# A change to a kernel

A Trainium2 kernel in raw Bass. Each change is traced through the code before it is run; then its result is given, and at the end why.

## The inputs

From the reference program:

~~~python
kernel_name = 'mk_adaln_d2_jaxref_r8_ace0a3'
~~~

The reference program's inputs, by name, type and shape:

~~~text
L0_attn_x: float32 [1, 1024, 512]
L0_attn_A_log: float32 [512, 16]
L0_attn_D: float32 [512]
L0_attn_x_proj_w: float32 [48, 512]
L0_attn_dt_proj_w: float32 [512, 16]
L0_attn_dt_proj_b: float32 [512]
L0_ffn_base_W: float32 [512, 512]
L0_ffn_base_b: float32 [512]
L0_ffn_router_W: float32 [15, 512]
L0_ffn_router_b: float32 [15]
L0_ffn_A: float32 [8, 16, 512]
L0_ffn_B: float32 [8, 512, 16]
L0_ffn_expert_map: int32 [15]
L0_c: float32 [1, 512]
L0_wmod: float32 [512, 3072]
L1_attn_w_attn: float32 [512, 1536]
L1_attn_b_attn: float32 [1536]
L1_attn_w_proj: float32 [512, 512]
L1_attn_b_proj: float32 [512]
L1_ffn_w_gate: float32 [1376, 512]
L1_ffn_w_up: float32 [1376, 512]
L1_ffn_w_down: float32 [512, 1376]
L1_c: float32 [1, 512]
L1_wmod: float32 [512, 3072]
~~~

## The kernel

This version passes the check below. Parts that the changes do not touch are left out, as marked.

~~~python
import math
from contextlib import ExitStack
import numpy as np
import concourse.bass as bass
from concourse import mybir
SQRT_HALF = 0.5 ** 0.5
P = 128
T, D = 1024, 512
NT, DC = T // P, D // P
HALF = 512
NS, RANK = 16, 16
E, R, NR = 8, 16, 15
NH, HD = 32, 16
GH = 4
NG = NH // GH
INTER = 1376
IC = (INTER + P - 1) // P
EPS = 1e-5
QK_ORDER = ((0, 0), (4, 0), (1, 0), (0, 1), (4, 1), (5, 0), (1, 1), (5, 1),
            (2, 0), (6, 0), (3, 0), (7, 0), (2, 1), (6, 1), (3, 1), (7, 1))
S_QK = 9
QK_FIRST = 2
LEAD = 12
MAGIC = 12582912.0
LOW = -3e38
TERMS = ((0, 0), (1, 0), (2, 0), (0, 1), (1, 1), (0, 2))
ATT_R = 3
ATT_A = 24
ATT_W = len(TERMS) + 1
ATT_K = HD * ATT_W
ATT_S = HD * len(TERMS) + ATT_A
ATT_ALL = ATT_S + ATT_R
LOADS = 2 * len(TERMS) + 2
# ... lines 34 to 37 left out
ALU = mybir.AluOpType
ACT = mybir.ActivationFunctionType
AX = mybir.AxisListType.X
UNITS = (
# ... lines 42 to 46 left out
    ((2, 512, 512, 0),),
    ((3, 512, 512, 0),),
    ((4, 512, 512, 0),),
    ((5, 640, 384, 0), (7, 896, 128, 384)),
)
NU = len(UNITS)
FU = NU * GH
U_A = 3
SUNITS = tuple(u for i in range(NT) for u in
               [(None, i, kb) for kb in range(i // 4 * 4, i + 1)] + [(j, i, 0) for j in range(GH) if i >= 4])
SU = len(SUNITS)
assert SU == FU
S_ALL = NG * SU
S_PRO = SU + LEAD
T_AT = 4
S_RING, S_POS, T_POS = [], [], []
# ... lines 63 to 69 left out
C_BANK, B_BANK, DA_BANK = 4, 5, 6
def program(nc, a, out):
    ctx = ExitStack()
    with ctx:
        KB = 1024
        base = 16512
        def at(name, kb, shape, dt=F32, off=0):
            return nc.alloc_sbuf_tensor_at(name, shape, dt, offset=base + int(kb * KB) + off)
        x_tok = at("x_tok", 0, [P, NT, D])
# ... lines 79 to 83 left out
        def tiny(name, shape, dt=F32):
            n = int(np.prod(shape[1:])) * (2 if dt == BF16 else 4)
            t = nc.alloc_sbuf_tensor_at(name, shape, dt, offset=base + small[0])
            small[0] += (n + 31) // 32 * 32
            assert small[0] <= 30 * KB
            return t
        identf = tiny("identf", [P, P])
        identb = tiny("identb", [P, P], BF16)
# ... lines 92 to 106 left out
        bqk = tiny("bqk", [P, 8])
        state = tiny("state", [P, DC * NS])
        wrk = at("wrk", 30, [P, 512])
        F_AT, H_AT, WP_AT, G_AT = 32, 80, 96, 104
# ... lines 111 to 113 left out
        OT = at("OT", F_AT + 43, [P, T])
        hT = at("hT", H_AT, [P, DC, T])
        AO = at("AO", H_AT, [P, NT, D])
# ... lines 117 to 126 left out
        RG = G_AT + 72
# ... lines 128 to 161 left out
        V = at("V", G_AT + 70, [P, NT, NH, 32])
        prob = at("prob", G_AT, [P, 4, GH, HALF])
        stack = [at("stack0", G_AT + 54, [P, 2, GH, T], BF16), at("stack1", F_AT + 22, [P, 2, GH, T], BF16),
                 at("stack2", G_AT + 32, [P, 2, GH, T], BF16)]
        negm = at("negm", G_AT + 102, [P, P], BF16)
        mrow = at("mrow", 30, [P, NT, GH, NT])
        rr = at("rr", 31, [P, GH * NT])
        rd = at("rd", 31, [GH * NT, P], off=128)
        r3 = at("r3", G_AT + 53, [GH * NT, 3, P], BF16)
        negT = at("negT", 31, [P, P], BF16, off=768)
        rec = at("rec", 31, [P, 2, 4, GH], off=640)
        AOT = at("AOT", G_AT + 54, [P, DC, T])
# ... lines 174 to 183 left out
        ps = ctx.enter_context(nc.psum_tensor("ps", [P, 8, HALF], F32))
        parts_dram = nc.dram_tensor("parts_dram", (3, 2 * D, T), BF16, kind="Internal").ap()
        sems = {}
        def sem(name):
            if name not in sems:
                sems[name] = ctx.enter_context(nc.semaphore(name))
            return sems[name]
        for n in ("in_c in_x0 in_x1 in_wb in_w1 in_id in_misc in_l0 in_lf in_attn in_proj in_gate in_up in_down wd_p0 wd_p1 wd_p2 wd_r0 wd_r1 in_att "
                  "c_exp c_silu nm cent mod_acc mod_mm mod_ev mod_ga mod_ab mod_gs negA setup "
                  "ln_ve ln_rstd ln_norm ln_tr ln_hT "
                  "xp_mm xp_in bc_part bc_sub xp_bc dt_mm sp_a sp_x sp_rd sp_e sp_w sp_ln sp_z sp_u sp_w1 sp_g sp_cl sp_pu dg "
                  "b_mm c_mm c_evac b_evac da_done dbx_done dbx3_done scan_done st_done hc_done sum_done ym yt "
                  "x0 ar_mm r_soft r_exp hw_done hw_tr hw_evac f0_mm f0_y x1 x1pre bias0 "
                  "qk_mm qk_evac qk_split v_mm v_done "
                  "s_mm m_done r_part rec_done r_rdy rt_mm rt_evac st_mm exp_done pv_done ot_evac ot_tr ao_done v_ones "
                  "neg_mm neg_done aot_tr aot_evac pj_mm pj_y x2 x2pre bias1 "
                  "g_mm f_exp f_sgn f_y0 f_out dn_mm dn_y0 dn_sgn dn_y dn_done out_dma dchain pchain achain").split():
            sem(n)
        in_wa = [sem(f"in_wa{k}") for k in range(DC)]
        qk_wr = [sem(f"qk_wr{i}") for i in range(3)]
        stk = [sem(f"stk{i}") for i in range(3)]
        rrow = [sem(f"rrow{i}") for i in range(3)]
        S = sems
        block = ctx.enter_context(nc.Block())
        def half(h):
            return slice(h * HALF, (h + 1) * HALF)
        def tile(t):
            return slice(t * P, (t + 1) * P)
        def s_early(i):
            return 0 if i < S_QK else (3 * (i - S_QK) + 4) // 2
        def s_steps(t, k):
            early = s_early(15)
            return early + (S_PRO - early) * (t * DC + k + 1) // (NT * DC)
        def qk_bank(i):
            return i if i < 4 else 4 + i % 4
        def ln_bank(l, h):
            return 4 * (1 - h) if l == 0 else 4 * h
        def pj_bank(t):
            return (0, 1, 2, 6, 4, 5, 7, 6)[t]
        N_ALL = 2 * NS
        def dbx_count(n, c):
            return n * DC + c + 1 if n < NS else NS * DC + (n - NS) * (DC - 1) + c + 1
        def prep_act(n):
            return range(4 * (n - 1), min(4 * n, 7 * DC)) if 1 <= n < NS else range(0)
        PREP = ((0, 0), (0, 1), (1, 0), (2, 0), (3, 0), (0, 2), (1, 1), (2, 1), (3, 1), (0, 3), (1, 2), (2, 2), (3, 2),
                (1, 3), (2, 3), (3, 3))
        CLAMP = {4: 0, 5: 1, 8: 2, 11: 3}
        def prep_pool(n):
            return PREP[16 * (n - 3) // 12:16 * (n - 2) // 12] if 3 <= n < NS - 1 else ()
        SLOTS = {}
# ... lines 234 to 242 left out
        MODS = [m_ for m_ in sorted(SLOTS) if SLOTS[m_][0] != "y"]
        MOD_NO = {m_: i_ for i_, m_ in enumerate(MODS)}
        MM_L0, MM_ALL, EV_ALL = 9, 1 + len(MODS), 2 + len(MODS)
        AR_BANK = (0, 1, 4, 5)
        F0_BANK = (2, 3, 6, 7, 4, 5, 6, 7)
        def M_of(i):
            return min(P, INTER - (i % IC) * P)
        @block.sync
        def _(sp):
            def load(dst, src, s):
                sp.dma_start(dst, src).then_inc(s, 16)
# ... lines 254 to 284 left out
            def load_rows(s):
                for j in range(GH):
                    load(stack[s][ATT_W - 1:ATT_K:ATT_W, 0, j, :].bitcast(U16), a["qconst"][0:HD], S["in_att"])
                    load(stack[s][ATT_K:ATT_S, 0, j, :].bitcast(U16), a["qconst"][HD:ATT_A], S["in_att"])
                    load(stack[s][ATT_S:ATT_ALL, 1, j, :].bitcast(U16), a["kones"], S["in_att"])
# ... lines 290 to 294 left out
            def load_stack(g):
                def rows(part, first):
                    at_ = first + g * GH * HD
                    return parts_dram[part, at_:at_ + GH * HD, :].rearrange("(d h) t -> d (h t)", h=GH)
                for n, (qp, kp) in enumerate(TERMS):
                    load(stack[g % 3][n:ATT_K:ATT_W, 0, :, :], rows(qp, 0), stk[g % 3])
                    load(stack[g % 3][n:ATT_K:ATT_W, 1, :, :], rows(kp, D), stk[g % 3])
                load(stack[g % 3][ATT_W - 1:ATT_K:ATT_W, 1, :, :].bitcast(U16), a["alibi"][g][0:HD], stk[g % 3])
                load(stack[g % 3][ATT_K:ATT_S, 1, :, :].bitcast(U16), a["alibi"][g][HD:ATT_A], stk[g % 3])
# ... lines 304 to 315 left out
            def load_shift(g):
                sp.wait_ge(S["rt_evac"], g + 1)
                for r in range(3):
                    load(stack[g % 3][ATT_S + r:ATT_S + r + 1, 0, :, :]
                         .rearrange("o h (i c) -> o (h i) c", c=P), r3[:, r, :], rrow[g % 3])
# ... lines 321 to 340 left out
        def _(pool):
            n = [0]
            def link(ins):
                n[0] += 1
                ins.then_inc(S["pchain"], 1)
                pool.wait_ge(S["pchain"], n[0])
# ... lines 347 to 349 left out
            def ln_rstd(l, h):
                pool.wait_ge(S["ln_ve"], 2 * l + h + 1)
                pool.tensor_tensor(rstd[:, 4 * h:4 * h + 4], veps[:, 4 * h:4 * h + 4], mhalf[:, 0:4], ALU.pow) \
                    .then_inc(S["ln_rstd"], 1)
            def pre_add(l, s, row):
                for t in range(NT):
                    pool.wait_ge(S["ln_norm"], NT * l + t + 1)
                    pool.tensor_tensor(x_tok[:, t, :], x_tok[:, t, :], row, ALU.add).then_inc(S[s], 1)
            ln_rstd(0, 0)
            ln_rstd(0, 1)
            def prepare(step, c):
# ... lines 361 to 368 left out
                elif step == 2:
                    pool.wait_ge(S["pchain"], n[0])
                    pool.tensor_tensor(dt, dt, lg, ALU.add).then_inc(S["pchain"], 1)
                    n[0] += 1
                else:
                    pool.wait_ge(S["pchain"], n[0])
                    pool.tensor_tensor(uT[:, c, half(1)], dt, hT[:, c, half(1)], ALU.mult).then_inc(S["sp_pu"], 1)
            def driven(m):
                pool.wait_ge(S["b_evac"], m - NS + 1)
                pool.tensor_tensor(dB3[m % 2], uT[:, DC - 1, half(1)], B_sb[:], ALU.mult).then_inc(S["dbx3_done"], 1)
# ... lines 379 to 401 left out
            ln_rstd(2, 0)
            ln_rstd(2, 1)
            pool.wait_ge(S["bias1"], 16 * 2 + 1)
            pre_add(2, "x2pre", bpc[:])
            pool.wait_ge(S["ln_tr"], 3 * NT)
            pool.memset(V[:, :, :, HD:32], 1.0).then_inc(S["v_ones"], 1)
            ln_rstd(3, 0)
            ln_rstd(3, 1)
            for i in range(IC + 1):
                for part, k in ((0, i), (1, i - 1)):
                    if 0 <= k < IC:
                        M = M_of(k)
                        pool.wait_ge(S[f"wd_p{part}"], k + 1)
# ... lines 415 to 417 left out
        def _(act):
            n = [0]
            def link(ins):
                n[0] += 1
                ins.then_inc(S["achain"], 1)
                act.wait_ge(S["achain"], n[0])
            A_ = act.activation
            act.preload_act_table_set("natural_log_exp_and_others")
            act.wait_ge(S["in_c"], 16)
            A_(ce[:], cc[:], ACT.Exp, scale=-1.0).then_inc(S["c_exp"], 1)
            def ln_out(l, layer, jshift, jscale, halves=(0, 1)):
                for h in halves:
                    act.wait_ge(S["ln_tr"], NT * l + 4 * h + 4)
                    if h == 0 and l:
                        act.wait_ge(S["mod_ev"], EV_ALL)
                    for c in range(DC):
                        A_(hT[:, c, half(h)], ps[:, ln_bank(l, h) + c, :], ACT.Identity,
                           scale=modc[:, layer, jscale, c:c + 1], bias=modc[:, layer, jshift, c:c + 1]) \
                            .then_inc(S["ln_hT"], 1)
# ... lines 437 to 442 left out
            for t in range(1, 4):
                act.wait_ge(S["cent"], t)
                A_(xn0[:, t, :], xn0[:, t, :], ACT.Copy, scale=rstd[:, t:t + 1]).then_inc(S["ln_norm"], 1)
            act.wait_ge(S["in_misc"], 16 * 5)
            A_(nA[:], nA[:], ACT.Exp).then_inc(S["negA"], 1)
            for c in range(DC):
                A_(dgD[:, c, :], identf[:], ACT.Copy, scale=Dp[:, c:c + 1]).then_inc(S["dg"], 1)
            act.wait_ge(S["mod_mm"], 1)
            A_(modc[:, 0, 0, :], ps[:, 0, 0:DC], ACT.Copy).then_inc(S["mod_ev"], 1)
# ... lines 452 to 454 left out
            def bc_part(h, part):
                if part:
                    act.wait_ge(S["bc_sub"], 2 * h + part)
                else:
                    act.wait_ge(S["xp_in"], h + 1)
                A_(BCs[32 * part:32 * part + 32, half(h)], ps[32:64, 0, :], ACT.Copy, scale=-1.0) \
                    .then_inc(S["xp_bc" if part == 2 else "bc_part"], 1)
            def magnitude(c):
                act.wait_ge(S["dt_mm"], c + 1)
                A_(sp_log[:, c, :], ps[:, 4 + c, :], ACT.Abs).then_inc(S["sp_a"], 1)
            def soft(c):
                act.wait_ge(S["sp_a"], c + 1)
                A_(sp_exp[:, c, :], sp_log[:, c, :], ACT.Exp, scale=-1.0).then_inc(S["sp_x"], 1)
                act.wait_ge(S["sp_x"], c + 1)
                A_(uT[:, c, half(0)], sp_exp[:, c, :], ACT.Square, scale=SQRT_HALF).then_inc(S["sp_e"], 1)
                act.wait_ge(S["sp_w"], c + 1)
                A_(sp_log[:, c, :], sp_w[:, c, :], ACT.Ln).then_inc(S["sp_ln"], 1)
# ... lines 472 to 482 left out
            def z_out(c):
                act.wait_ge(S["dt_mm"], DC + (c if c else DC))
                A_(dtT[:, c, half(1)], ps[:, c, :], ACT.Copy).then_inc(S["sp_z"], 1)
            def keep_states(m, c):
                act.wait_ge(S["scan_done"], m * DC + c + 2)
                at_ = state[:].rearrange("p (c s) -> p c s", s=NS)
                A_(at_[:, c:c + 2, m:m + 1], hs[:, c:c + 2, HALF - 1:HALF], ACT.Copy).then_inc(S["st_done"], 2)
# ... lines 490 to 556 left out
            def copy_b(m):
                act.wait_ge(S["b_mm"], m + 1)
                if m > NS:
                    act.wait_ge(S["dbx3_done"], m - NS)
                A_(B_sb[:], ps[:, B_BANK, :], ACT.Copy).then_inc(S["b_evac"], 1)
            def copy_c(m):
                act.wait_ge(S["c_mm"], m + 1)
                if m >= 2:
                    act.wait_ge(S["hc_done"], (m - 1) * DC)
                A_(C_sb[:, m % 2, :], ps[:, C_BANK, :], ACT.Copy).then_inc(S["c_evac"], 1)
            def y_out(h, c):
                act.wait_ge(S["sum_done"], (NS * h + NS - 1) * DC + c + 1)
                A_(dtT[:, c, half(h)], ps[:, c, :], ACT.Copy).then_inc(S["ym"], 1)
            for m in range(N_ALL):
# ... lines 571 to 588 left out
                if NS < m <= NS + DC:
                    c = m - NS - 1
                    act.wait_ge(S["mod_ga"], 1)
                    A_(dgA[:, c, :], identf[:], ACT.Copy, scale=modc[:, 0, 2, c:c + 1]).then_inc(S["dg"], 1)
            for c in range(DC):
                y_out(1, c)
            ln_out(1, 0, 3, 4)
            act.wait_ge(S["r_soft"], 1)
            A_(prb[:], lgt[:], ACT.Exp).then_inc(S["r_exp"], 1)
            for b in range(2):
                act.wait_ge(S["hw_tr"], 4 * b + 4)
                A_(hwT[:, half(b)], ps[:, b, :], ACT.Copy).then_inc(S["hw_evac"], 1)
            ln_out(2, 1, 0, 1, (0,))
            for i in range(16):
                if i == QK_FIRST:
                    ln_out(2, 1, 0, 1, (1,))
                act.wait_ge(S["qk_mm"], i + 1)
                if i >= 2:
                    act.wait_ge(S["qk_split"], i - 1)
                ob = QK_ORDER[i][0]
                A_(qkf[:, i % 2, :], ps[:, qk_bank(i), :], ACT.Identity, bias=bqk[:, ob:ob + 1],
                   scale=1.0 / HD if ob < DC else 1.0).then_inc(S["qk_evac"], 1)
            def evacuate(g, b):
                act.wait_ge(S["pv_done"], g * NU + (U_A + 1 if b == 0 else NU))
                if g:
                    act.wait_ge(S["ot_tr"], 2 * (g - 1) + b + 1)
                A_(OT[:, half(b)], ps[:, 6 + b, :], ACT.Copy).then_inc(S["ot_evac"], 1)
            for F in range(NG * FU):
                g, f = F // FU, F % FU
                u, j = F // GH, F % GH
                act.wait_ge(S["st_mm"], F + 1)
                if j == 0 and u >= 4:
                    act.wait_ge(S["pv_done"], u - 3)
                A_(prob[:, u % 4, j, :], ps[:, 3 + F % 3, :], ACT.Exp).then_inc(S["exp_done"], 1)
                if g and f == 4:
                    evacuate(g - 1, 1)
                if f == 20:
                    evacuate(g, 0)
            evacuate(NG - 1, 1)
            ln_out(3, 1, 3, 4, (0,))
            for i in range(2 * IC):
                if i == 1:
                    ln_out(3, 1, 3, 4, (1,))
                ib, s = i % IC, i % 2
                M = min(P, INTER - ib * P)
# ... lines 634 to 645 left out
                link(A_(f_e[0:M, s, :], f_e[0:M, s, :], ACT.Ln, bias=1.0))
                A_(f_e[0:M, s, :], f_e[0:M, s, :], ACT.Exp, scale=-1.0).then_inc(S["f_exp"], 1)
                act.wait_ge(S["f_y0"], i + 1)
                if i >= 2:
# ... lines 650 to 657 left out
        def _(pe):
            mm = pe.matmul
            def ln_transpose(l, h):
                for t in range(4 * h, 4 * h + 4):
                    pe.wait_ge(S["ln_norm"], NT * l + t + 1)
                    for c in range(DC):
                        ins = pe.transpose(ps[:, ln_bank(l, h) + c, (t % 4) * P:(t % 4 + 1) * P],
                                           (xn0[:, t, c * P:(c + 1) * P] if l == 0 else
                                            xn8[:, t, c * P:(c + 1) * P] if l == 1 else
                                            xn2[:, t, c * P:(c + 1) * P] if l == 2 else
                                            xn[:, t % 2, c * P:(c + 1) * P]), identf[:])
                    ins.then_inc(S["ln_tr"], 1)
            def mod_cols(cols, bank):
                for j in cols:
                    for c in range(DC):
                        ins = mm(ps[:, bank, j * DC + c:j * DC + c + 1], wmod[:, 0, j * D + c * P:j * D + (c + 1) * P],
                           ones[:, 0:1], start=True, stop=True)
                return ins
            def busy(count, bank):
                flat = ones[:].bitcast(BF16)
                for _i in range(count):
                    mm(ps[:, bank, 0:2 * P], flat[:, 0:P], flat, start=True, stop=True)
# ... lines 680 to 688 left out
            def x_proj(h):
                for kk in range(DC):
                    pe.wait_ge(S["ln_hT"], 4 * h + kk + 1)
                    ins = mm(ps[0:64, 0, :], xpw[:, kk, :], hT[:, kk, half(h)], start=(kk == 0), stop=(kk == DC - 1))
                ins.then_inc(S["xp_mm"], 1)
            def dt_proj(h, c):
                mm(ps[:, 4 * (1 - h) + c, :], dtw[:, c * P:(c + 1) * P], dtin[:], start=True, stop=True) \
                    .then_inc(S["dt_mm"], 1)
            def bc_rest(h, part):
                rows = slice(32 * part, 32 * part + 32)
                pe.wait_ge(S["bc_part"], 2 * h + part + 1)
                mm(ps[32:64, 0, :], identb[rows, rows], BCs[rows, half(h)], start=False, stop=True, skip_group_check=True) \
                    .then_inc(S["bc_sub"], 1)
            def slot_read(m):
                if m in SLOTS:
                    if SLOTS[m][0] == "y":
                        pe.wait_ge(S["x0"], SLOTS[m][3] + 1)
                    else:
                        pe.wait_ge(S["mod_ev"], 3 + MOD_NO[m])
# ... lines 708 to 720 left out
            def broadcast_c(m):
                h, s = m // NS, m % NS
                if m:
                    pe.wait_ge(S["c_evac"], m)
                if m <= NS:
                    slot_read(m - 1)
                elif m - 2 >= NS:
                    slot_read(m - 2)
                mm(ps[:, C_BANK, :], sel[:, s + NS:s + NS + 1].to_broadcast([96, P]), BCs[:, half(h)],
                   start=True, stop=True).then_inc(S["c_mm"], 1)
            def broadcast(m):
                broadcast_b(m)
                broadcast_c(m)
# ... lines 734 to 776 left out
            def y_start(h, c):
                if h:
                    pe.wait_ge(S["ym"], c + 1)
                mm(ps[:, c, :], dgD[:, c, :], hT[:, c, half(h)], start=True, stop=False, skip_group_check=True)
            def turn(c):
                pe.wait_ge(S["ym"], DC + c + 1)
                for t in range(4, NT):
                    ins = mm(ps[:, t, c * P:(c + 1) * P], dtT[:, c, tile(t)], dgA[:, c, :], start=True, stop=True)
                    if c == DC - 1:
                        ins.then_inc(S["yt"], 1)
# ... lines 787 to 825 left out
            def router(h):
                for t in range(4 * h, 4 * h + 4):
                    for k in range(DC):
                        if t == 4 * h:
                            pe.wait_ge(S["ln_hT"], 9 + 4 * h + k)
                        ins = mm(ps[:, AR_BANK[t // 2], (t % 2) * 256:(t % 2) * 256 + E * R + NR], hT[:, k, tile(t)],
                                 war[:, k, :], start=(k == 0), stop=(k == DC - 1))
                    ins.then_inc(S["ar_mm"], 1)
            def base_out(t):
                for k in range(DC):
                    mm(ps[:, F0_BANK[t], :], hT[:, k, tile(t)], wbase[:, k, :], start=(k == 0), stop=False)
            def lora_out(t):
                mm(ps[:, F0_BANK[t], :], hwT[:, tile(t)], wlb[:], start=False, stop=True).then_inc(S["f0_mm"], 1)
            ln_transpose(1, 0)
            pe.wait_ge(S["in_lf"], 48)
# ... lines 841 to 861 left out
            def ring_free(pos):
                if pos >= 3:
                    what, k = S_RING[pos - 3]
                    if what == "S":
                        pe.wait_ge(S["m_done"], k + 1)
                    else:
                        pe.wait_ge(S["rt_evac"], k + 1)
            def shift_transpose(g):
                ring_free(T_POS[g])
                pe.wait_ge(S["r_rdy"], g + 1)
                pe.transpose(ps[0:GH * NT, T_POS[g] % 3, 0:P], rr[:], identf[:]).then_inc(S["rt_mm"], 1)
            def scores(n):
                g, (j, i, kb) = n // SU, SUNITS[n % SU]
                if n % SU == T_AT and g:
                    shift_transpose(g - 1)
                if n % SU == 0:
                    pe.wait_ge(stk[g % 3], 16 * LOADS * (g // 3 + 1))
                    if g == 2:
                        pe.wait_ge(S["in_att"], 16 * (1 + 3 * 3 * GH))
                ring_free(S_POS[n])
                bank = S_POS[n] % 3
                qk = stack[g % 3]
                if j is None:
                    for j_ in range(GH):
                        ins = mm(ps[:, bank, tile(j_)], qk[0:ATT_S, 0, j_, tile(i)], qk[0:ATT_S, 1, j_, tile(kb)],
                                 start=True, stop=True)
                else:
                    ins = mm(ps[:, bank, :], qk[0:ATT_S, 0, j, tile(i)], qk[0:ATT_S, 1, j, 0:HALF], start=True, stop=True)
                ins.then_inc(S["s_mm"], 1)
            def transposed_scores(F):
                g, u, j = F // FU, F // GH % NU, F % GH
                if F % FU == 0:
                    pe.wait_ge(rrow[g % 3], 16 * 3 * (g // 3 + 1))
                if F >= 3:
                    pe.wait_ge(S["exp_done"], F - 2)
                bank = 3 + F % 3
                qk = stack[g % 3]
                for kb, q0, w, col in UNITS[u]:
                    diag = q0 == kb * P
                    ins = mm(ps[:, bank, col:col + w], qk[0:ATT_ALL, 1, j, tile(kb)], qk[0:ATT_ALL, 0, j, q0:q0 + w],
                             start=True, stop=not diag)
                    if diag:
                        ins = mm(ps[:, bank, col:col + P], identb[:], negm[:], start=False, stop=True)
                ins.then_inc(S["st_mm"], 1)
            def weighted_values(U, piece):
                g, u = U // NU, U % NU
                if piece == 0:
                    if u == 0 and g:
                        pe.wait_ge(S["ao_done"], 2 * g - 1)
                    if u == 2 and g:
                        pe.wait_ge(S["ao_done"], 2 * g)
                    pe.wait_ge(S["exp_done"], GH * (U + 1))
                kb, q0, w, col = UNITS[u][piece]
                b = q0 // HALF
                for j in range(GH):
                    ins = mm(ps[32 * j:32 * j + 32, 6 + b, q0 % HALF:q0 % HALF + w],
                             V[:, kb, g * GH + j, :], prob[:, U % 4, j, col:col + w],
                             start=(kb == 0), stop=(u == NU - 1 or (u == U_A and b == 0)), skip_group_check=True)
                if piece == len(UNITS[u]) - 1:
                    ins.then_inc(S["pv_done"], 1)
            def back(g, b):
                pe.wait_ge(S["ot_evac"], 2 * g + b + 1)
                for t in range(4):
                    ins = pe.transpose(ps[:, 6 + b, tile(t)], OT[:, (4 * b + t) * P:(4 * b + t + 1) * P], identf[:])
                ins.then_inc(S["ot_tr"], 1)
            pe.wait_ge(S["in_attn"], 16)
            n = 0
            for i, (ob, h) in enumerate(QK_ORDER):
# ... lines 930 to 933 left out
                if i >= 8:
                    pe.wait_ge(S["qk_evac"], i - 3)
                for k in range(DC):
                    ins = mm(ps[:, qk_bank(i), :], wattn[:, k, ob * P:(ob + 1) * P], hT[:, k, half(h)],
                             start=(k == 0), stop=(k == DC - 1))
                ins.then_inc(S["qk_mm"], 1)
                while n < s_early(i):
                    if n == 0:
                        pe.wait_ge(S["in_att"], 16 * (1 + 2 * 3 * GH))
                        mm(ps[:, 2, 0:P], negm[:], identb[:], start=True, stop=True).then_inc(S["neg_mm"], 1)
                    if n == 2:
                        pe.wait_ge(S["neg_done"], 1)
                    scores(n)
                    n += 1
            for t in range(NT):
                if t < 4:
                    pe.wait_ge(S["qk_evac"], 13 + t)
                else:
                    pe.wait_ge(S["v_done"], t - 3)
# ... lines 953 to 962 left out
            AO_SETS = ((0, 0), (0, 1), (0, 2), (1, 0), (1, 1), (1, 2), (0, 3), (1, 3))
            def turn(n, bank):
                h, c = AO_SETS[n]
                for t in range(4 * h, 4 * h + 4):
                    ins = pe.transpose(ps[:, bank, tile(t % 4)], AO[:, t, c * P:(c + 1) * P], identf[:])
                ins.then_inc(S["aot_tr"], 1)
            def project(t, k):
                pe.wait_ge(S["aot_evac"], AO_SETS.index((t // 4, k)) + 1)
                ins = mm(ps[:, pj_bank(t), :], AOT[:, k, tile(t)], wproj[:, k, :], start=(k == 0), stop=(k == DC - 1),
                         skip_group_check=True)
                if k == DC - 1:
                    ins.then_inc(S["pj_mm"], 1)
            def last_group(f):
                if f == 2:
                    pe.wait_ge(S["m_done"], S_ALL)
                    pe.wait_ge(S["rt_evac"], NG)
                    pe.wait_ge(S["ao_done"], 2 * (NG - 2))
                if 2 <= f < 5:
                    turn(f - 2, f - 2)
                if 6 <= f < 9:
                    pe.wait_ge(S["aot_evac"], f - 5)
                    turn(f - 3, f - 6)
                if f == 11:
                    pe.wait_ge(S["in_proj"], 16)
                if 11 <= f < 20:
                    t, k = (f - 11) // 3, (f - 11) % 3
                    if k == 0:
                        pe.wait_ge(S["aot_evac"], 4 + t)
                    project(t, k)
                if f == 22:
                    back(NG - 1, 0)
                if f == 25:
                    pe.wait_ge(S["ao_done"], 2 * NG - 1)
                    turn(6, 6)
                if 28 <= f < 31:
                    project(f - 28, 3)
                if 31 <= f < 35:
                    project(3, f - 31)
            for F in range(NG * FU):
                g, f = F // FU, F % FU
                U, j = F // GH - 1, F % GH
                if F + S_PRO < S_ALL:
                    scores(F + S_PRO)
                if F + S_PRO == S_ALL + T_AT:
                    shift_transpose(NG - 1)
                transposed_scores(F)
                if U >= 0 and 0 <= j - 2 < len(UNITS[U % NU]):
                    weighted_values(U, j - 2)
                if g and f == 8:
                    back(g - 1, 1)
                if f == 24 and g < NG - 1:
                    back(g, 0)
                if g == NG - 1:
                    last_group(f)
            for piece in range(len(UNITS[NU - 1])):
                weighted_values(NG * NU - 1, piece)
            for k in range(3):
                project(4, k)
            back(NG - 1, 1)
            for k in range(3):
                project(5, k)
            pe.wait_ge(S["ao_done"], 2 * NG)
            turn(7, 3)
            project(4, 3)
            project(5, 3)
            ln_transpose(3, 0)
            for k in range(DC):
                project(6, k)
            pe.wait_ge(S["pj_y"], 4)
            for k in range(DC):
                project(7, k)
            pe.wait_ge(S["in_gate"], 16)
            pe.wait_ge(S["in_up"], 16)
            for i in range(2 * IC):
                if i == 1:
                    pe.wait_ge(S["pj_y"], NT)
                    ln_transpose(3, 1)
                h, ib, s = i // IC, i % IC, i % 2
                M = M_of(i)
# ... lines 1042 to 1050 left out
            for t in range(NT):
# ... lines 1052 to 1054 left out
                for k in range(IC):
                    M = M_of(k)
# ... lines 1057 to 1061 left out
        def _(v):
            n = [0]
            def link(ins):
                n[0] += 1
                ins.then_inc(S["dchain"], 1)
                v.wait_ge(S["dchain"], n[0])
            ts, tt, stt = v.tensor_scalar, v.tensor_tensor, v.scalar_tensor_tensor
            def ln_stats(tiles):
                for t in tiles:
                    v.bn_stats(stats[:, t, :], x_tok[:, t, :]).then_inc(S["dchain"], 1)
                    n[0] += 1
            def ln_var(h):
                v.wait_ge(S["dchain"], n[0])
                for t in range(4 * h, 4 * h + 4):
                    v.bn_aggr(mv[:, t, :], stats[:, t, :]).then_inc(S["dchain"], 1)
                    n[0] += 1
                v.wait_ge(S["dchain"], n[0])
                ts(veps[:, 4 * h:4 * h + 4], mv[:, 4 * h:4 * h + 4, 1], EPS, None, ALU.add).then_inc(S["ln_ve"], 1)
            def ln_norm(l, h, part=(0, 4)):
                v.wait_ge(S["ln_rstd"], 2 * l + h + 1)
                for t in range(4 * h + part[0], 4 * h + part[1]):
                    if l == 3:
                        v.wait_ge(S["ln_tr"], NT * l + t - 1)
                    ts(xn0[:, t, :] if l == 0 else xn8[:, t, :] if l == 1 else xn2[:, t, :] if l == 2 else xn[:, t % 2, :],
                       x_tok[:, t, :], mv[:, t, 0:1], rstd[:, t:t + 1], ALU.subtract, ALU.mult) \
                        .then_inc(S["ln_norm"], 1)
            def gate(dst, src, tmp):
                link(ts(tmp, src, 0.0, 2.0, ALU.is_ge, ALU.mult))
                link(stt(dst, tmp, 1.0, src, ALU.subtract, ALU.mult))
                link(ts(dst, dst, 0.25, None, ALU.max))
                link(stt(dst, tmp, 1.0, dst, ALU.subtract, ALU.mult))
# ... lines 1093 to 1099 left out
            ln_var(0)
            ts(nmean[:], mv[:, 0:4, 0], -1.0, None, ALU.mult).then_inc(S["nm"], 1)
            v.wait_ge(in_wa[0], 16)
            v.wait_ge(S["c_silu"], 1)
# ... lines 1104 to 1115 left out
            ln_norm(0, 1)
            v.wait_ge(S["xp_mm"], 1)
            v.wait_ge(S["setup"], 2)
            v.tensor_copy(dtin[0:RANK, :], ps[0:RANK, 0, :]).then_inc(S["xp_in"], 1)
            v.wait_ge(S["negA"], 1)
            v.wait_ge(S["in_misc"], 16 * 5)
            ts(bqk[:, 0:4], bqk[:, 0:4], 1.0 / HD, None, ALU.mult).then_inc(S["negA"], 1)
            ts(nA[:], nA[:], -1.0, None, ALU.mult).then_inc(S["negA"], 1)
            def chain(ins):
                n[0] += 1
                ins.then_inc(S["dchain"], 1)
                return n[0]
            def excess(b):
                v.wait_ge(S["sp_w"], b + 1)
                v.wait_ge(S["sp_ln"], b + 1)
                return chain(stt(sp_log[:, b, :], sp_w[:, b, :], 1.0, sp_log[:, b, :], ALU.subtract, ALU.subtract))
            def plus(c):
                v.wait_ge(S["sp_x"], c + 1)
                ts(sp_w[:, c, :], sp_exp[:, c, :], 1.0, None, ALU.add).then_inc(S["sp_w"], 1)
            plus(0)
            for c in range(DC):
# ... lines 1137 to 1144 left out
                link(tt(lg, e, lg, ALU.subtract))
                stt(dt, ps[:, 4 + c, :], 0.0, lg, ALU.max, ALU.add).then_inc(S["sp_rd"], 1)
                if c == 0:
                    plus(2)
# ... lines 1149 to 1231 left out
            for t in range(NT):
                v.max(top[:, t, :], prb[:, t, :]).then_inc(S["dchain"], 1)
                n[0] += 1
            for t in range(NT):
# ... lines 1236 to 1256 left out
            gate(gb1[:], gb1[:], wrk[:])
            def gated(mmsem, ysem, xsem, presem, bank, g, start=0, end=NT, norm=None):
                for t in range(start, end + 2):
                    if t < end:
                        v.wait_ge(S[mmsem], t + 1)
                        if t >= 2:
                            v.wait_ge(S[xsem], t - 1)
                        tt(yst[:, t % 2, :], ps[:, bank(t), :], g[:], ALU.mult).then_inc(S[ysem], 1)
                    if start + 1 <= t <= end:
                        v.wait_ge(S[ysem], t)
                        v.wait_ge(S[presem], t)
                        tt(x_tok[:, t - 1, :], x_tok[:, t - 1, :], yst[:, (t - 1) % 2, :], ALU.add) \
                            .then_inc(S[xsem], 1)
                    if t >= start + 2:
                        v.wait_ge(S[xsem], t - 1)
                        ln_stats((t - 2,))
                        if t - 2 in (NT // 2 - 1, NT - 1):
                            ln_var((t - 2) // 4)
                            if t - 2 < NT // 2 and norm is not None:
                                ln_norm(norm, 0)
            gated("f0_mm", "f0_y", "x1", "x1pre", lambda t: F0_BANK[t], gb0, norm=2)
            ln_norm(2, 1)
            link(v.memset(mrow[:], LOW))
            def value(t):
                v.wait_ge(S["v_mm"], t + 1)
                tt(V[:, t, :, 0:HD], ps[:, 4 + t % 4, :].rearrange("p (h d) -> p h d", d=HD),
                   vbc[:].rearrange("p (h d) -> p h d", d=HD), ALU.add).then_inc(S["v_done"], 1)
            def maximum(n):
                j, i, kb = SUNITS[n % SU]
                bank = S_POS[n] % 3
                if n % SU == 0 and n:
                    v.wait_ge(S["r_rdy"], n // SU)
                if n == 0:
                    v.wait_ge(S["neg_mm"], 1)
                    v.tensor_copy(negT[:], ps[:, 2, 0:P]).then_inc(S["neg_done"], 1)
                    v.wait_ge(S["neg_done"], 1)
                v.wait_ge(S["s_mm"], n + 1)
                if kb == i:
                    for j_ in range(GH):
                        ins = v.tensor_tensor_reduce(ps[:, bank, tile(j_)], ps[:, bank, tile(j_)], negT[:], 1.0, LOW,
                                                     ALU.add, ALU.max, mrow[:, kb, j_, i:i + 1])
                    ins.then_inc(S["m_done"], 1)
                elif j is None:
                    v.reduce_max(mrow[:, kb, :, i], ps[:, bank, :].rearrange("p (j c) -> p j c", c=P), AX) \
                        .then_inc(S["m_done"], 1)
                else:
                    v.reduce_max(mrow[:, 0, j, i:i + 1], ps[:, bank, :], AX).then_inc(S["m_done"], 1)
                g = n // SU
                if n % SU == SU - 1:
                    v.wait_ge(S["m_done"], n + 1)
                    if g:
                        v.wait_ge(S["rt_mm"], g)
                    v.tensor_reduce(rr[:], mrow[:].rearrange("p k j i -> p (j i) k"), AX, ALU.max, negate=True) \
                        .then_inc(S["r_rdy"], 1)
                if g and n % SU == T_AT - 1:
                    split_shift(g - 1)
            def split_shift(g):
                v.wait_ge(S["rt_mm"], g + 1)
                if g:
                    v.wait_ge(rrow[(g - 1) % 3], 16 * 3 * ((g - 1) // 3 + 1))
                pr = ps[0:GH * NT, T_POS[g] % 3, 0:P]
                v.tensor_copy(r3[:, 0, :], pr).then_inc(S["r_part"], 1)
                v.wait_ge(S["r_part"], g * 3 + 1)
                tt(rd[:], pr, r3[:, 0, :], ALU.subtract).then_inc(S["r_part"], 1)
                v.wait_ge(S["r_part"], g * 3 + 2)
                v.tensor_copy(r3[:, 1, :], rd[:]).then_inc(S["r_part"], 1)
                v.wait_ge(S["r_part"], g * 3 + 3)
                tt(r3[:, 2, :], rd[:], r3[:, 1, :], ALU.subtract).then_inc(S["rt_evac"], 1)
            def turned(n, bank):
                h, c = ((0, 0), (0, 1), (0, 2), (1, 0), (1, 1), (1, 2), (0, 3), (1, 3))[n]
                v.wait_ge(S["aot_tr"], n + 1)
                v.tensor_copy(AOT[:, c, half(h)], ps[:, bank, :]).then_inc(S["aot_evac"], 1)
            def normalise(g, b):
                v.wait_ge(S["ot_tr"], g * 2 + (b + 1))
                o = ps[:, 6 + b, :].rearrange("p (t j d) -> p t j d", t=4, d=32)
                v.reciprocal(rec[:, b, :, :], o[:, :, :, HD]).then_inc(S["rec_done"], 1)
                v.wait_ge(S["rec_done"], g * 2 + (b + 1))
                tt(AO[:, 4 * b:4 * b + 4, g * (GH * HD):(g + 1) * (GH * HD)].rearrange("p t (j d) -> p t j d", d=HD),
                   o[:, :, :, 0:HD], rec[:, b, :, :].unsqueeze(3).to_broadcast([P, 4, GH, HD]), ALU.mult) \
                    .then_inc(S["ao_done"], 1)
            n_ = 0
            for i in range(16):
                s, s3 = i % 2, i % 3
                v.wait_ge(S["qk_evac"], i + 1)
                if i >= 3:
                    v.wait_ge(qk_wr[s3], 16 * (i // 3))
# ... lines 1343 to 1346 left out
                while n_ < s_early(i):
                    maximum(n_)
                    n_ += 1
            v.wait_ge(S["bias1"], 32)
            tt(bpc[:], bpc[:], ga1[:], ALU.mult).then_inc(S["bias1"], 1)
            for t in range(NT):
                while n_ < s_steps(t, 0):
# ... lines 1354 to 1361 left out
            for F in range(NG * FU):
                g, f = F // FU, F % FU
                if F + S_PRO < S_ALL:
                    maximum(F + S_PRO)
                if F + S_PRO == S_ALL + T_AT:
                    split_shift(NG - 1)
                if g and f == 11:
                    normalise(g - 1, 1)
                if f == 27 and g < NG - 1:
                    normalise(g, 0)
                if F == FU * (NG - 1) + 8:
                    for n_ in range(6):
                        turned(n_, n_ % 3)
            normalise(NG - 1, 0)
            turned(6, 6)
# ... lines 1377 to 1382 left out
            def trunc(y, s, M, sgn_sem, sgn_count, dst):
                link(ts(f_a[0:M, s, :].bitcast(I32), y.bitcast(I32), 0x7FFFFFFF, None, ALU.bitwise_and))
                link(ts(f_m[0:M, s, :], f_a[0:M, s, :], MAGIC, None, ALU.add))
                link(stt(f_a[0:M, s, :], f_m[0:M, s, :], MAGIC, f_a[0:M, s, :], ALU.subtract, ALU.subtract))
                link(stt(f_m[0:M, s, :], f_a[0:M, s, :], 0.0, f_m[0:M, s, :], ALU.is_gt, ALU.subtract))
                v.wait_ge(sgn_sem, sgn_count)
                return stt(dst, f_m[0:M, s, :], MAGIC, f_s[0:M, s, :], ALU.add, ALU.mult)
            for i in range(2 * IC):
                h, ib, s = i // IC, i % IC, i % 2
                M = M_of(i)
# ... lines 1393 to 1396 left out
                link(tt(f_y[0:M, s, :], f_r[0:M, s, :], ps[0:M, 2 * s + 1, :], ALU.mult))
                ts(f_y[0:M, s, :], f_y[0:M, s, :], -128.0, 127.0, ALU.max, ALU.min).then_inc(S["f_y0"], 1)
                v.wait_ge(S["f_y0"], i + 1)
                trunc(f_y[0:M, s, :], s, M, S["f_sgn"], i + 1, inter[0:M, ib, half(h)]).then_inc(S["f_out"], 1)
            for t in range(NT):
                s = t % 2
                v.wait_ge(S["dn_mm"], t + 1)
                link(ts(f_y[:, s, :], ps[:, 4 + t % 4, :], -128.0, -128.0, ALU.mult, ALU.max))
                ts(f_y[:, s, :], f_y[:, s, :], 127.0, None, ALU.min).then_inc(S["dn_y0"], 1)
                v.wait_ge(S["dn_y0"], t + 1)
                link(trunc(f_y[:, s, :], s, P, S["dn_sgn"], t + 1, f_r[:, s, :]))
# ... lines 1408 to 1410 left out
def bf16_bits(x):
    b = np.ascontiguousarray(x, dtype=np.float32).view(np.uint32)
    return ((b + 0x7FFF + ((b >> 16) & 1)) >> 16).astype(np.uint16)
def bf16_value(b):
    return (b.astype(np.uint32) << 16).view(np.float32)
def alibi_slopes():
    cp2 = 2 ** math.floor(math.log2(NH))
    b = 2 ** (-2 ** (-(math.log2(cp2) - 3)))
    return (b ** np.arange(1, cp2 + 1, dtype=np.float32)).astype(np.float32)
def constants():
    def three(x):
        h = bf16_bits(x)
        m = bf16_bits(x - bf16_value(h))
        return h, m, bf16_bits(x - bf16_value(h) - bf16_value(m))
    sl = alibi_slopes()
    p = np.arange(P)
    j = np.arange(T)
    qconst = np.zeros((ATT_A, T), np.float32)
    alibi = np.zeros((NG, GH, ATT_A, T), np.uint16)
    for b in range(NT):
        qconst[3 * b:3 * b + 3, b * P:(b + 1) * P] = 1.0
        for n, part in enumerate(three(sl[:, None] * (j - (b * P + 64)).astype(np.float32)[None, :])):
            alibi[:, :, 3 * b + n, :] = part.reshape(NG, GH, T)
    return {
        "ident": np.eye(P, dtype=np.float32), "identb": bf16_bits(np.eye(P)),
        "sel": bf16_bits(-np.tile(np.eye(2 * NS), (3, 1))),
        "negm": bf16_bits(np.where(p[:, None] > p[None, :], -1e38, 0.0)),
        "qconst": bf16_bits(qconst), "kones": bf16_bits(np.ones((ATT_R, T))), "alibi": np.ascontiguousarray(alibi.transpose(0, 2, 1, 3)),
        "eidx": np.tile(np.arange(E, dtype=np.float32)[None, :, None], (P, 1, NR)),
    }
def kernel(**inp):
    from concourse import bacc
    from concourse.bass_utils import run_bass_kernel_spmd
# ... lines 1444 to 1453 left out
    arrays = dict(
# ... lines 1455 to 1458 left out
        D=cols(g["L0_attn_D"]),
# ... lines 1460 to 1470 left out
    aps = {k: nc.dram_tensor(f"in_{k}", x.shape, mybir.dt.from_np(x.dtype), kind="ExternalInput").ap()
           for k, x in arrays.items()}
    out = nc.dram_tensor("out_x", (T, D), F32, kind="ExternalOutput").ap()
# ... lines 1474 to 1477 left out
~~~

## The check

Each version is built for the chip and then run in the instruction-level simulator with its race detector on. The run must end, and the outputs must be finite and agree with the reference within bounds. A version can fail by a data race, a semaphore race, a deadlock, NaN or inf, wrong values, a read of memory that it has not written, or a refusal by the build. The simulator fills memory that was never written with NaN and refuses most reads of bytes that still belong to an earlier tile.

## Change 1, to the kernel above

~~~diff
--- before.py
+++ after.py
@@ -21,6 +21,7 @@
 S_QK = 9
 QK_FIRST = 2
 LEAD = 12
+PV_LAG = 7
 MAGIC = 12582912.0
 LOW = -3e38
 TERMS = ((0, 0), (1, 0), (2, 0), (0, 1), (1, 1), (0, 2))
@@ -50,6 +51,7 @@
     ((5, 640, 384, 0), (7, 896, 128, 384)),
 )
 NU = len(UNITS)
+DIAG = tuple([col // P for kb, q0, w, col in pieces if q0 == kb * P] for pieces in UNITS)
 FU = NU * GH
 U_A = 3
 SUNITS = tuple(u for i in range(NT) for u in
@@ -196,7 +198,7 @@
                   "x0 ar_mm r_soft r_exp hw_done hw_tr hw_evac f0_mm f0_y x1 x1pre bias0 "
                   "qk_mm qk_evac qk_split v_mm v_done "
                   "s_mm m_done r_part rec_done r_rdy rt_mm rt_evac st_mm exp_done pv_done ot_evac ot_tr ao_done v_ones "
-                  "neg_mm neg_done aot_tr aot_evac pj_mm pj_y x2 x2pre bias1 "
+                  "neg_mm neg_done masked aot_tr aot_evac pj_mm pj_y x2 x2pre bias1 "
                   "g_mm f_exp f_sgn f_y0 f_out dn_mm dn_y0 dn_sgn dn_y dn_done out_dma dchain pchain achain").split():
             sem(n)
         in_wa = [sem(f"in_wa{k}") for k in range(DC)]
@@ -405,6 +407,14 @@
             pre_add(2, "x2pre", bpc[:])
             pool.wait_ge(S["ln_tr"], 3 * NT)
             pool.memset(V[:, :, :, HD:32], 1.0).then_inc(S["v_ones"], 1)
+            for F in range(NG * FU):
+                U, j = F // GH, F % GH
+                on = DIAG[U % NU]
+                if on:
+                    pool.wait_ge(S["exp_done"], F + 1)
+                    w = prob[:, U % 4, j, :].rearrange("p (n c) -> p n c", c=P)[:, on[0]:on[-1] + 1:max(1, on[-1] - on[0]), :]
+                    pool.affine_select(w, w, [[0, len(on)], [1, P]], ALU.is_ge, 0.0, base=0, channel_multiplier=-1) \
+                        .then_inc(S["masked"], 1)
             ln_rstd(3, 0)
             ln_rstd(3, 1)
             for i in range(IC + 1):
@@ -620,9 +630,9 @@
                 if j == 0 and u >= 4:
                     act.wait_ge(S["pv_done"], u - 3)
                 A_(prob[:, u % 4, j, :], ps[:, 3 + F % 3, :], ACT.Exp).then_inc(S["exp_done"], 1)
-                if g and f == 4:
+                if g and f == 5:
                     evacuate(g - 1, 1)
-                if f == 20:
+                if f == 21:
                     evacuate(g, 0)
             evacuate(NG - 1, 1)
             ln_out(3, 1, 3, 4, (0,))
@@ -897,11 +907,8 @@
                 bank = 3 + F % 3
                 qk = stack[g % 3]
                 for kb, q0, w, col in UNITS[u]:
-                    diag = q0 == kb * P
                     ins = mm(ps[:, bank, col:col + w], qk[0:ATT_ALL, 1, j, tile(kb)], qk[0:ATT_ALL, 0, j, q0:q0 + w],
-                             start=True, stop=not diag)
-                    if diag:
-                        ins = mm(ps[:, bank, col:col + P], identb[:], negm[:], start=False, stop=True)
+                             start=True, stop=True)
                 ins.then_inc(S["st_mm"], 1)
             def weighted_values(U, piece):
                 g, u = U // NU, U % NU
@@ -911,6 +918,8 @@
                     if u == 2 and g:
                         pe.wait_ge(S["ao_done"], 2 * g)
                     pe.wait_ge(S["exp_done"], GH * (U + 1))
+                    if DIAG[u]:
+                        pe.wait_ge(S["masked"], GH * (g * sum(map(bool, DIAG)) + sum(map(bool, DIAG[0:u + 1]))))
                 kb, q0, w, col = UNITS[u][piece]
                 b = q0 // HALF
                 for j in range(GH):
@@ -989,9 +998,9 @@
                     if k == 0:
                         pe.wait_ge(S["aot_evac"], 4 + t)
                     project(t, k)
-                if f == 22:
+                if f == 23:
                     back(NG - 1, 0)
-                if f == 25:
+                if f == 26:
                     pe.wait_ge(S["ao_done"], 2 * NG - 1)
                     turn(6, 6)
                 if 28 <= f < 31:
@@ -1000,17 +1009,17 @@
                     project(3, f - 31)
             for F in range(NG * FU):
                 g, f = F // FU, F % FU
-                U, j = F // GH - 1, F % GH
+                U, piece = (F - PV_LAG) // GH, (F - PV_LAG) % GH
                 if F + S_PRO < S_ALL:
                     scores(F + S_PRO)
                 if F + S_PRO == S_ALL + T_AT:
                     shift_transpose(NG - 1)
                 transposed_scores(F)
-                if U >= 0 and 0 <= j - 2 < len(UNITS[U % NU]):
-                    weighted_values(U, j - 2)
-                if g and f == 8:
+                if U >= 0 and piece < len(UNITS[U % NU]):
+                    weighted_values(U, piece)
+                if g and f == 9:
                     back(g - 1, 1)
-                if f == 24 and g < NG - 1:
+                if f == 25 and g < NG - 1:
                     back(g, 0)
                 if g == NG - 1:
                     last_group(f)
@@ -1365,9 +1374,9 @@
                     maximum(F + S_PRO)
                 if F + S_PRO == S_ALL + T_AT:
                     split_shift(NG - 1)
-                if g and f == 11:
+                if g and f == 12:
                     normalise(g - 1, 1)
-                if f == 27 and g < NG - 1:
+                if f == 28 and g < NG - 1:
                     normalise(g, 0)
                 if F == FU * (NG - 1) + 8:
                     for n_ in range(6):
~~~

### Trace

1. The hunks, in order.
- `PV_LAG = 7`: new constant for the TensorE main loop.
- `DIAG`: per unit, the 128-column blocks of the score bank that hold a diagonal piece.
- Semaphore `masked` is added.
- Pool loop: `affine_select` in place on `prob[:, U % 4, j, ...]`, waits `exp_done`, increments `masked`.
- ScalarE: `evacuate` moves from f = 4, 20 to f = 5, 21 (`OT`, banks 6 and 7).
- `transposed_scores`: the `identb`/`negm` matmul into banks 3 to 5 is removed, and every piece has `stop=True`.
- `weighted_values`: new wait on `masked`.
- `last_group`: `back` moves 22 to 23, `turn(6, 6)` 25 to 26.
- Main TensorE loop: the value lag goes from 6 to 7 and `back` moves to f = 9, 25.
- VectorE: `normalise` moves to f = 12, 28.

2. Sizes. `SUNITS` has (1+2+3+4)·2 + 4·4 = 36 entries, so FU = 36, NU = 9, NG = 8, and F runs 0 to 287. Units 0 to 4 are left out. The printed units 5 to 7 have q0 = 512 with kb = 2, 3, 4, so DIAG is [], [], [0]. Unit 8 has 640 = 5·128 and 896 = 7·128, so DIAG[8] = [0, 3].

3. Is the new operand legal and correctly shaped? `prob` is SBUF, which GpSimd may reach. For unit 8 the slice is `0:4:3`, blocks 0 and 3, shape [128, 2, 128], matching the pattern `[[0, 2], [1, 128]]`. For unit 7 it is `0:1:1`, one block. The affine value is column − partition, kept where it is ≥ 0. Partition is the key and column the query, so key > query is filled with 0, the same set as `negm` (`p[:, None] > p[None, :]`). The whole slot was written by `A_(prob[:, u % 4, j, :], ...)`, and `pool.wait_ge(S["exp_done"], F + 1)` orders the read after it. Consecutive Pool selects touch different j or slots, each on its own partitions, so the Trainium skill's GPSIMD Engine Reference warning on cores reading one another's writes does not apply.

4. Does the `masked` count match? Pool increments once per F with non-empty DIAG, in F order, so GH per such unit. The wait is GH·(g·total + count up to u), exactly the count after the last j of unit U. For g = 0, u = 8 this is 4·total. Only Pool increments it. The next ScalarE overwrite of slot U % 4 waits `pv_done >= u - 3`, which follows `weighted_values(U)`, which follows `masked`. The chain is closed.

5. Does the Pool position block anything? The loop stands after the `v_ones` memset and before `ln_rstd(3, 0)`. The latter waits for `ln_ve` of layer 3, which needs projections that follow all units, so Pool's loop ends earlier. The removed matmul carried no wait, and `negm` is still read for `negT`.

6. Lag against the `prob` ring. Unit U's pieces issue at F = 4U+7+piece. ScalarE at F = 4(U+4) waits `pv_done >= U+1`. TensorE `transposed_scores(F)` waits `exp_done >= F-2`, so it blocks on that only at F = 4U+19. A piece index is at most 3, giving F ≤ 4U+10. In the final trip, F = 287 gives U = 70, piece 0. U = 70 is u = 7 with one piece, and U = 71 runs after the loop. Every unit is covered.

7. Evacuation order. `evacuate(g-1, 1)` at ScalarE f = 5 waits `pv_done >= 9g`. Unit 8 of g−1 issues at f = 32+7−36 = 3 and 4, needing only exps and `masked` selects of the previous group. `back(g-1, 1)` at f = 9 and `normalise(g-1, 1)` at VectorE f = 12 follow. Unit 2 of g waits `ao_done >= 2g` at f = 15. VectorE's `maximum(F + 48)` at f = 12 needs `scores` of TensorE trip f = 12, which is before 15, so no cycle. For bank 6, unit 3 ends by f = 19+pieces−1. With two pieces that is f = 20, and TensorE f = 20 needs `exp_done` only up to f = 17, so the wait at ScalarE f = 21 is met. `back(g, 0)` is at 25, `normalise` at 28, and unit 0 of g+1 waits `ao_done >= 2g+1` at f = 7. Everything shifted by one together.

8. Last group. `back(7, 0)` at f = 23 follows the evacuation at 21. `turn(6, 6)` at 26 waits `ao_done >= 15` from `normalise(7, 0)` after VectorE's loop. `project(0, 3)` at 28 waits `aot_evac >= 7` from `turned(6, 6)`. `project(3, ·)` writes bank 6 from f = 31 and follows that wait in TensorE program order. Units 4 to 8 printed write bank 7, since q0 ≥ 512. At f = 2, `ao_done >= 12` and the turns read `AO` columns of groups 0 to 5, unchanged. `turned` at VectorE f = 8 needs `aot_tr >= 6` from TensorE f = 8. No new cycle arises.

9. Can the unmasked exponent overflow? The shift row comes from `maximum`, where diagonal blocks use `tensor_tensor_reduce(..., negT[:], ...)`, so the maximum covers only keys ≤ query. Before the change, masked entries held −1e38 before `ACT.Exp`. Now `A_(prob..., ps[:, 3 + F % 3, :], ACT.Exp)` sees the raw future scores minus that causal maximum.

10. Size of those entries. `alibi_slopes` has cp2 = 32 and b = 2^(−2^(−2)) = 0.8409, so head 0 has slope 0.841 and head 1 has 0.707. The bias is slope·(j − (128b + 64)), which rises with key index j. For query 0 of a tile and key 127 of the same tile, head 0 exceeds the query's own key by 0.841·127 = 106.8. The causal maximum is near the own-key value, because bias falls for earlier keys and q·k is scaled by 1/16. fp32 exp overflows above 88.7. Head 0 crosses that at distance 106, and head 1 reaches 0.707·127 = 89.8. So `prob` receives +inf on unit 0, j = 0 of group 0 if that unit holds a diagonal piece, and in any case at units 7 and 8 of group 0.

11. Does the inf survive? `affine_select` replaces exactly the key > query entries with 0.0 as a selection, not a product, and `weighted_values` waits for `masked`. Every inf lies in a diagonal block, since off-diagonal pieces hold only keys below the query. So the value matmuls read finite data and the outputs stay finite. The inf does exist in `prob` between the activation and the select, on every schedule. The Trainium skill's ScalarE page describes high saturation and special results, but does not say whether the simulator stops on an intermediate inf.

12. Weighing. Counts, ring reuse and the shifted schedule close, with no race or deadlock found. The one certain new event is an overflowing `Exp` writing inf into `prob` in group 0, from arguments up to about 107. The stated check demands finite outputs, and the select removes the inf before any arithmetic reads it. The riskiest new access is the value matmul reading `prob` diagonal blocks, closed by `pe.wait_ge(S["masked"], ...)`. The forecast is a pass, with the inf on the way as the main remaining risk.

Verdict before the run: it passes the check (chance of passing: 57 in 100).

### Result

The version produced NaN or inf.

~~~text
NonfiniteError: dt.float32@ps_set+1536:[[4096, 128], [1, 512]]_acted has 237 nonfinite elements, 0.36163330078125%
~~~

## Trying a fix

Steps 10 and 11 found it: 1536 is three 512-wide banks, so `ps_set+1536` names bank 3, whose `ACT.Exp` result holds 237 nonfinite elements of 65536. A repair must lower every exponent before `ACT.Exp`, equally for all keys of a query; the shift row does that.

~~~diff
--- before.py
+++ after.py
@@ -1327,5 +1327,5 @@
                 v.tensor_copy(r3[:, 0, :], pr).then_inc(S["r_part"], 1)
                 v.wait_ge(S["r_part"], g * 3 + 1)
-                tt(rd[:], pr, r3[:, 0, :], ALU.subtract).then_inc(S["r_part"], 1)
+                stt(rd[:], pr, 40.0, r3[:, 0, :], ALU.subtract, ALU.subtract).then_inc(S["r_part"], 1)
                 v.wait_ge(S["r_part"], g * 3 + 2)
                 v.tensor_copy(r3[:, 1, :], rd[:]).then_inc(S["r_part"], 1)
~~~

Arguments near 107 fall to about 67, below 88.7, while the causal maximum sits near −40, far above fp32 underflow near −87. The factor multiplies the values and the `HD` ones column alike, so `rec` cancels it, including rounding of the shift. Semaphores and extents are unchanged. Remaining risks are larger q·k spread than assumed and a fault in the new Pool schedule that the early stop hid. Both weigh less than the margin gained. Chance of passing: 82 in 100.

The patched version passed the check.

The run confirms that the lowered shift keeps every `ACT.Exp` result finite and the outputs within bounds; the patched version was not run on a chip. It cures the fault and keeps the Pool mask. It gives up range: causal entries now underflow from about 47 below the maximum, not 87. "A repair must lower every exponent" is false: clamping only the masked arguments would also do. The margin rests on the inputs.

## Why change 1 failed

The rule comes from the message and agrees with the check's "NaN or inf": the simulator stops on a non-finite activation result, whatever overwrites it later.

Before the change, `mm(..., identb[:], negm[:], start=False, stop=True)` put −1e38 on the key > query entries ahead of `ACT.Exp`.

On a chip (not run), likely only the checker objects, since `affine_select` fills those entries with 0.0 before `masked` releases the matmuls.

The trace in hindsight. Steps 9 and 10 hold on recount: 0.841·127 = 106.8, threshold distance 106, 0.707·127 = 89.8. Two remarks do not match the printed code. Step 8 called unit 4 printed, but only units 5 to 8 are. Step 5 said that `ln_ve` of layer 3 needs projections that follow all units, but the projections of tiles 0 to 3 issue by f = 34, before the value matmuls of U = 70 and 71; the VectorE lines that raise `ln_ve` for that layer are left out. That the Pool position blocks nothing still stands, since the Pool loop waits only on `exp_done`.

Step 12 went wrong: "The stated check demands finite outputs, and the select removes the inf before any arithmetic reads it." It assumed that only outputs are tested, although the check lists "NaN or inf" among its failures without that limit. Step 11 had established that the inf exists "on every schedule" and then left open whether the simulator stops on it. A certain non-finite result from `ACT.Exp` should have decided the forecast.

Step 11 placed the inf "in `prob` between the activation and the select". That is where the program puts it, but the message reports it on the activation's own result, named by its PSUM input, so the `affine_select` on that slot never came into play.

To carry over. When a causal mask moves from before an `Exp` to after it, compute the largest unmasked argument against 88.7, including any position bias and a maximum taken only over unmasked keys. An overflow there fails this check at the activation, even if a later select would overwrite it.
